# First version of a fused fp32 layernorm, cross-attention and dense-gated top-2 MoE FFN kernel in raw Bass with hand-placed semaphores

A Trainium2 kernel in raw Bass, reviewed for correctness before it was run.

## The reference

~~~python
import numpy as np
import jax
import jax.numpy as jnp
def _softmax(x, axis=-1):
    return jax.nn.softmax(x, axis=axis)
def _gelu(x):
    return jax.nn.gelu(x, approximate=True)
def _silu(x):
    return jax.nn.silu(x)
def _sigmoid(x):
    return jax.nn.sigmoid(x)
def _layernorm(x, axis=-1, eps=1e-05):
    m = jnp.mean(x, axis=axis, keepdims=True)
    v = jnp.var(x, axis=axis, keepdims=True)
    return (x - m) / jnp.sqrt(v + eps)
def _scatter_add(tgt, idx, src, axis=0):
    return tgt.at[idx].add(src)
def _segment_sum(src, seg, n):
    return jax.ops.segment_sum(src, seg, n)
kernel_name = 'mk_xattn_ffn_d1_seqx_r4_8e2e26'
def setup_inputs(seed: int=0):
    np.random.seed(seed)
    _w = jnp.asarray
    def _rec_inputs():
        import jax
        import jax.numpy as jnp
        _rk = jax.random.key(seed)
        x = -0.0003929 + 0.9999 * jax.random.normal(jax.random.fold_in(_rk, 1), (4, 512, 256), jnp.float32)
        _lenS = 512 - jax.random.randint(jax.random.fold_in(_rk, 7), (4,), 0, max(1, 512 // 4) + 1, jnp.int32)
        _lenS2 = 512 - jax.random.randint(jax.random.fold_in(_rk, 8), (4,), 0, max(1, 512 // 4) + 1, jnp.int32)
        _ctx_768P = jax.random.normal(jax.random.fold_in(_rk, 11), (4, 16, 192), jnp.float32)
        _ctx_768c = jax.random.dirichlet(jax.random.fold_in(_rk, 511), 0.3 * jnp.ones((16,), jnp.float32), (4, 512))
        _ctx_768t = jnp.einsum('bsk,bkd->bsd', _ctx_768c, _ctx_768P)
        _ctx_768t = _ctx_768t * jax.lax.rsqrt(jnp.mean(jnp.square(_ctx_768t)) + 1e-12) * 0.953939
        ctx_768 = -7.36909e-05 + 0.999899 * (_ctx_768t + 0.3 * jax.random.normal(jax.random.fold_in(_rk, 611), (4, 512, 192), jnp.float32))
        return (x, ctx_768)
    x, ctx_768 = _rec_inputs()
    def _L0_xattn_setup():
        import jax, jax.numpy as jnp
        import numpy as np
        IMG_DIM, TXT_DIM, HID = (256, 192, 256)
        B, LQ, LK = (8, 512, 512)
        key = jax.random.key(seed)
        ks = jax.random.split(key, 8)
        s_img = 1.0 / np.sqrt(IMG_DIM)
        s_txt = 1.0 / np.sqrt(TXT_DIM)
        return {'image_features': jax.random.normal(ks[0], (B, LQ, IMG_DIM), jnp.float32), 'text_features': jax.random.normal(ks[1], (B, LK, TXT_DIM), jnp.float32), 'Wq': jax.random.uniform(ks[2], (IMG_DIM, HID), jnp.float32, -s_img, s_img), 'bq': jax.random.uniform(ks[3], (HID,), jnp.float32, -s_img, s_img), 'Wk': jax.random.uniform(ks[4], (TXT_DIM, HID), jnp.float32, -s_txt, s_txt), 'bk': jax.random.uniform(ks[5], (HID,), jnp.float32, -s_txt, s_txt), 'Wv': jax.random.uniform(ks[6], (TXT_DIM, HID), jnp.float32, -s_txt, s_txt), 'bv': jax.random.uniform(ks[7], (HID,), jnp.float32, -s_txt, s_txt)}
    _L0_xattn_all = _L0_xattn_setup()
    _L0_xattn_in = {k: v for k, v in _L0_xattn_all.items() if k in ('Wq', 'bq', 'Wk', 'bk', 'Wv', 'bv')}
    del _L0_xattn_all
    def _L0_ffn_setup():
        import jax, jax.numpy as jnp
        import numpy as np
        B, S, H, M, E, K = (4, 512, 256, 1024, 8, 2)
        key = jax.random.key(seed)
        ks = jax.random.split(key, 6)
        x = jax.random.normal(ks[0], (B, S, H), dtype=jnp.float32)
        Wr = jax.random.normal(ks[1], (E, H), dtype=jnp.float32) * (1.0 / np.sqrt(H))
        W1 = jax.random.normal(ks[2], (E, M, H), dtype=jnp.float32) * np.sqrt(2.0 / (H + M))
        b1 = jax.random.normal(ks[3], (E, M), dtype=jnp.float32) * 1e-06
        W2 = jax.random.normal(ks[4], (E, H, M), dtype=jnp.float32) * np.sqrt(2.0 / (H + M))
        b2 = jax.random.normal(ks[5], (E, H), dtype=jnp.float32) * 1e-06
        return {'x': x, 'Wr': Wr, 'W1': W1, 'b1': b1, 'W2': W2, 'b2': b2}
    _L0_ffn_all = _L0_ffn_setup()
    _L0_ffn_in = {k: v for k, v in _L0_ffn_all.items() if k in ('Wr', 'W1', 'b1', 'W2', 'b2')}
    del _L0_ffn_all
    return {'x': x, 'ctx_768': ctx_768, 'L0_xattn_Wq': _L0_xattn_in['Wq'], 'L0_xattn_bq': _L0_xattn_in['bq'], 'L0_xattn_Wk': _L0_xattn_in['Wk'], 'L0_xattn_bk': _L0_xattn_in['bk'], 'L0_xattn_Wv': _L0_xattn_in['Wv'], 'L0_xattn_bv': _L0_xattn_in['bv'], 'L0_ffn_Wr': _L0_ffn_in['Wr'], 'L0_ffn_W1': _L0_ffn_in['W1'], 'L0_ffn_b1': _L0_ffn_in['b1'], 'L0_ffn_W2': _L0_ffn_in['W2'], 'L0_ffn_b2': _L0_ffn_in['b2']}
def reference(x, ctx_768, L0_xattn_Wq, L0_xattn_bq, L0_xattn_Wk, L0_xattn_bk, L0_xattn_Wv, L0_xattn_bv, L0_ffn_Wr, L0_ffn_W1, L0_ffn_b1, L0_ffn_W2, L0_ffn_b2):
    import jax
    import jax.numpy as jnp
    def _L0_xattn_ref(image_features, text_features, Wq, bq, Wk, bk, Wv, bv):
        import jax, jax.numpy as jnp
        import numpy as np
        IMG_DIM, TXT_DIM, HID = (256, 192, 256)
        B, LQ, LK = (8, 512, 512)
        query = jnp.einsum('bqi,ih->bqh', image_features, Wq) + bq
        key = jnp.einsum('bkt,th->bkh', text_features, Wk) + bk
        value = jnp.einsum('bkt,th->bkh', text_features, Wv) + bv
        scale = 1.0 / jnp.sqrt(jnp.asarray(HID, query.dtype))
        scores = jnp.einsum('bqh,bkh->bqk', query, key) * scale
        weights = jax.nn.softmax(scores, axis=-1)
        attended = jnp.einsum('bqk,bkh->bqh', weights, value)
        return attended
    def _L0_ffn_ref(x, Wr, W1, b1, W2, b2):
        import jax, jax.numpy as jnp
        import numpy as np
        B, S, H, M, E, K = (4, 512, 256, 1024, 8, 2)
        logits = jnp.einsum('bsh,eh->bse', x, Wr)
        probs = jax.nn.softmax(logits, axis=-1)
        top_v, top_i = jax.lax.top_k(probs, K)
        top_v = top_v / jnp.sum(top_v, axis=-1, keepdims=True)
        out = jnp.zeros_like(x)
        for e in range(E):
            w_e = jnp.sum(jnp.where(top_i == e, top_v, 0.0), axis=-1)
            h = jnp.einsum('bsh,mh->bsm', x, W1[e]) + b1[e]
            h = jax.nn.gelu(h, approximate=False)
            y = jnp.einsum('bsm,hm->bsh', h, W2[e]) + b2[e]
            out = out + y * w_e[..., None]
        return out
    x = x + _L0_xattn_ref(_layernorm(x, axis=-1), ctx_768, L0_xattn_Wq, L0_xattn_bq, L0_xattn_Wk, L0_xattn_bk, L0_xattn_Wv, L0_xattn_bv)
    x = x + _L0_ffn_ref(_layernorm(x, axis=-1), L0_ffn_Wr, L0_ffn_W1, L0_ffn_b1, L0_ffn_W2, L0_ffn_b2)
    return x
_drawn_inputs = setup_inputs
def setup_inputs(seed=0):
    import zlib
    import numpy as np
    out = dict(_drawn_inputs(seed))
    spreads = {}
    factors = {'L0_xattn_bq': 4.631, 'L0_xattn_bk': 8.0, 'L0_ffn_b1': 8.0, 'L0_ffn_b2': 8.0}
    for name, (base, spread) in spreads.items():
        noise = np.random.default_rng([zlib.crc32(name.encode()), seed]).standard_normal(out[name].shape)
        drawn = base * np.exp(spread * noise) if base else spread * noise
        out[name] = jnp.asarray(drawn.astype(out[name].dtype))
    for name, factor in factors.items():
        out[name] = (out[name] * factor).astype(out[name].dtype)
    return out
~~~

## The kernel

A first version; none has passed the check yet.

The kernel computes the whole block on one core: layernorm, cross-attention with residual, second layernorm, top-2 routing, then all eight experts accumulated under their gates. Five engine programs run concurrently and are ordered only by explicit semaphores. Projections share two PSUM banks, one drained by ScalarE and one by VectorE, following a use list from `projection_order()`. The value bias is folded into the residual, because softmax weights sum to one, and `rstd` comes from a GpSimd power so that ScalarE's tables are left alone.

~~~python
from contextlib import ExitStack
import concourse.bass as bass
from concourse import mybir
F32 = mybir.dt.float32
ALU = mybir.AluOpType
ACT = mybir.ActivationFunctionType
AX = mybir.AxisListType
P = 128
B, LQ, D = 4, 512, 256
LK, TXT = 512, 192
E, M = 8, 1024
EPS = 1e-5
SCALE = float(D) ** -0.5
QT = LQ // P
KT = LK // P
NT = B * QT
DC = D // P
MC = M // P
TXT2 = TXT - P
def projection_order():
    order = []
    def keys_values(b):
        order.extend([("k", b, 0), ("k", b, 1)] + [("v", b, t) for t in range(KT)])
    def queries(b):
        order.extend([("xt", b, 0), ("xt", b, 1), ("q", b, 0), ("q", b, 1)])
    def route(b):
        order.extend([("x2t", b, 0), ("x2t", b, 1), ("logits", b, 0), ("none", b, 0)])
    for b in range(B):
        keys_values(b)
        if b:
            route(b - 1)
        queries(b)
    route(B - 1)
    return {use: n for n, use in enumerate(order)}
def build(nc, x, ctxT, Wq, bq, Wk, bk, Wv, bv, WrT, W1T, b1, W2T, b2, out):
    uses = projection_order()
    with ExitStack() as ctx:
        def sb(name, shape, dt=F32):
            return ctx.enter_context(nc.sbuf_tensor(name, shape, dt))
        def psum(name, shape, dt=F32):
            return ctx.enter_context(nc.psum_tensor(name, shape, dt))
        def sem(name):
            return ctx.enter_context(nc.semaphore(name))
        ident = sb("ident", [P, P])
        zero = sb("zero", [P, P])
        wq_sb = sb("wq_sb", [P, DC, D])
        wk_sb = sb("wk_sb", [P, 2, D])
        wv_sb = sb("wv_sb", [P, 2, D])
        wr_sb = sb("wr_sb", [P, DC, E])
        bq_sb = sb("bq_sb", [P, DC])
        bqs_sb = sb("bqs_sb", [P, DC])
        bk_sb = sb("bk_sb", [P, DC])
        bv_sb = sb("bv_sb", [P, D])
        half = sb("half", [P, NT])
        rank8 = sb("rank8", [P, QT, E])
        x_sb = sb("x_sb", [P, 2, QT, D])
        ctx_sb = sb("ctx_sb", [P, 2, 2, LK])
        xn = sb("xn", [P, QT, D])
        xnT = sb("xnT", [P, DC, LQ])
        kT = sb("kT", [P, DC, LK])
        qT = sb("qT", [P, DC, LQ])
        v_sb = sb("v_sb", [P, KT, D])
        probs = sb("probs", [P, 2, LK])
        probsT = sb("probsT", [P, 2, KT, P])
        xbv = sb("xbv", [P, QT, D])
        stats = sb("stats", [P, 2, NT, 6])
        mv = sb("mv", [P, 2, NT, 2])
        vare = sb("vare", [P, 2, NT])
        rstd = sb("rstd", [P, 2, NT])
        negmax = sb("negmax", [P, NT])
        rowsum = sb("rowsum", [P, NT])
        rowinv = sb("rowinv", [P, NT])
        acc = sb("acc", [P, NT, D])
        xn2 = sb("xn2", [P, QT, D])
        x2T = sb("x2T", [P, DC, NT * P])
        lg = sb("lg", [P, NT, E])
        ez = sb("ez", [P, NT, E])
        rt = sb("rt", [P, 8, QT, E])
        rc = sb("rc", [P, 12, QT])
        gates = sb("gates", [P, NT, E])
        w1_sb = sb("w1_sb", [P, 2, DC, M])
        w2_sb = sb("w2_sb", [P, 2, MC, D])
        b1_sb = sb("b1_sb", [P, E, MC])
        b2_sb = sb("b2_sb", [P, E, D])
        g_sb = sb("g_sb", [P, MC, LQ])
        yt = sb("yt", [P, 2, D])
        proj = [psum(f"proj{i}", [P, 512]) for i in range(2)]
        s_ps = [psum(f"s_ps{i}", [P, 512]) for i in range(2)]
        t_ps = [psum(f"t_ps{i}", [P, 512]) for i in range(2)]
        o_ps = [psum(f"o_ps{i}", [P, 512]) for i in range(2)]
        w_in = sem("w_in"); b_in = sem("b_in")
        x_in = [sem(f"x_in{i}") for i in range(2)]
        ctx_in = [sem(f"ctx_in{i}") for i in range(2)]
        consts = sem("consts"); bqs_ready = sem("bqs_ready")
        proj_full = sem("proj_full")
        proj_free = [sem("proj_free_act"), sem("proj_free_dve")]
        ln_var = sem("ln_var"); ln_rstd = sem("ln_rstd"); xn_ready = sem("xn_ready")
        ln2_var = sem("ln2_var"); ln2_rstd = sem("ln2_rstd"); xn2_ready = sem("xn2_ready")
        xbv_ready = sem("xbv_ready")
        s_full = sem("s_full"); max_ready = sem("max_ready"); p_ready = sem("p_ready")
        t_full = sem("t_full"); pt_ready = [sem("pt_act"), sem("pt_dve")]
        o_full = sem("o_full"); x2_ready = sem("x2_ready")
        lz_ready = sem("lz_ready"); ez_ready = sem("ez_ready")
        chain = sem("chain"); pchain = sem("pchain")
        w1_in = [sem(f"w1_in{i}") for i in range(2)]
        h_full = sem("h_full"); g_ready = sem("g_ready")
        y_full = sem("y_full"); y_added = sem("y_added")
        stored = sem("stored")
        block = ctx.enter_context(nc.Block())
        @block.sync
        def _(sp):
            for t, a in ((wk_sb, Wk), (wv_sb, Wv)):
                sp.dma_start(t[:, 0, :], a[0:P, :]).then_inc(w_in, 16)
                sp.dma_start(t[0:TXT2, 1, :], a[P:TXT, :]).then_inc(w_in, 16)
            for b in range(B):
                if b >= 2:
                    sp.wait_ge(proj_full, uses["v", b - 2, KT - 1] + 1)
                    sp.wait_ge(xn_ready, b - 1)
                    sp.wait_ge(xbv_ready, b - 1)
                sp.dma_start(ctx_sb[:, b % 2, 0, :], ctxT[b, 0:P, :]).then_inc(ctx_in[b % 2], 16)
                sp.dma_start(ctx_sb[0:TXT2, b % 2, 1, :], ctxT[b, P:TXT, :]).then_inc(ctx_in[b % 2], 16)
                sp.dma_start(x_sb[:, b % 2, :, :], x[b].rearrange("(t p) d -> p t d", p=P)).then_inc(x_in[b % 2], 16)
                if b == 0:
                    sp.dma_start(wq_sb[:], Wq.rearrange("(c p) n -> p c n", p=P)).then_inc(w_in, 16)
                    sp.dma_start(wr_sb[:], WrT.rearrange("(c p) n -> p c n", p=P)).then_inc(w_in, 16)
            for e in range(E):
                if e >= 2:
                    sp.wait_ge(y_full, (e - 1) * NT)
                sp.dma_start(w1_sb[:, e % 2, :, :], W1T[e].rearrange("(c p) m -> p c m", p=P)).then_inc(w1_in[e % 2], 16)
                sp.dma_start(w2_sb[:, e % 2, :, :], W2T[e].rearrange("(c p) d -> p c d", p=P)).then_inc(w1_in[e % 2], 16)
            sp.wait_ge(y_added, E * NT)
            sp.dma_start(out.rearrange("(t p) d -> p t d", p=P), acc[:]).then_inc(stored, 16)
            sp.wait_ge(stored, 16)
        @block.gpsimd
        def _(pool):
            nc.gpsimd.memset(zero[:], 0.0).then_inc(pchain, 1)
            nc.gpsimd.memset(half[:], -0.5).then_inc(consts, 1)
            pool.wait_ge(pchain, 1)
            nc.gpsimd.affine_select(out=ident[:], in_=zero[:], compare_op=ALU.not_equal, fill=1.0, base=0,
                                    pattern=[[-1, P]], channel_multiplier=1).then_inc(consts, 1)
            nc.gpsimd.iota(rank8[:], pattern=[[0, QT], [-1, E]], base=E, channel_multiplier=0,
                           allow_small_or_imprecise_dtypes=True).then_inc(consts, 1)
            pool.dma_start(bq_sb[:], bq).then_inc(b_in, 16)
            pool.dma_start(bk_sb[:], bk).then_inc(b_in, 16)
            pool.dma_start(bv_sb[:], bv.partition_broadcast(P)).then_inc(b_in, 16)
            pool.dma_start(b1_sb[:], b1).then_inc(b_in, 16)
            pool.dma_start(b2_sb[:], b2.partition_broadcast(P)).then_inc(b_in, 16)
            pool.wait_ge(b_in, 80)
            pool.wait_ge(consts, 3)
            def rsqrt(which, b, var, done):
                pool.wait_ge(var, b + 1)
                nc.gpsimd.tensor_tensor(rstd[:, which, b * QT:(b + 1) * QT], vare[:, which, b * QT:(b + 1) * QT],
                                        half[:, b * QT:(b + 1) * QT], ALU.pow).then_inc(done, 1)
            rsqrt(0, 0, ln_var, ln_rstd)
            for b in range(B):
                pool.wait_ge(x_in[b % 2], 16 * (b // 2 + 1))
                if b:
                    pool.wait_ge(x2_ready, QT * b)
                for q in range(QT):
                    i = nc.gpsimd.tensor_tensor(xbv[:, q, :], x_sb[:, b % 2, q, :], bv_sb[:], ALU.add)
                i.then_inc(xbv_ready, 1)
                if b + 1 < B:
                    rsqrt(0, b + 1, ln_var, ln_rstd)
                rsqrt(1, b, ln2_var, ln2_rstd)
        @block.tensor
        def _(pe):
            pe.wait_ge(consts, 3)
            pe.wait_ge(w_in, 96)
            def begin(use):
                n = uses[use]
                if n >= 2:
                    pe.wait_ge(proj_free[n % 2], n // 2)
                return proj[n % 2]
            def keys_values(b):
                pe.wait_ge(ctx_in[b % 2], 32 * (b // 2 + 1))
                rows = [P, TXT2]
                for c in range(DC):
                    bank = begin(("k", b, c))
                    for t in range(2):
                        i = nc.tensor.matmul(bank[:, 0:LK], wk_sb[0:rows[t], t, c * P:(c + 1) * P],
                                             ctx_sb[0:rows[t], b % 2, t, :], start=(t == 0), stop=(t == 1))
                    i.then_inc(proj_full, 1)
                for k in range(KT):
                    bank = begin(("v", b, k))
                    for t in range(2):
                        i = nc.tensor.matmul(bank[:, 0:D], ctx_sb[0:rows[t], b % 2, t, k * P:(k + 1) * P],
                                             wv_sb[0:rows[t], t, :], start=(t == 0), stop=(t == 1))
                    i.then_inc(proj_full, 1)
            def transposed(name, b, src, ready):
                pe.wait_ge(ready, b + 1)
                for c in range(DC):
                    bank = begin((name, b, c))
                    for q in range(QT):
                        i = nc.tensor.transpose(bank[:, q * P:(q + 1) * P], src[:, q, c * P:(c + 1) * P], ident[:])
                    i.then_inc(proj_full, 1)
            def queries(b):
                transposed("xt", b, xn, xn_ready)
                pe.wait_ge(proj_free[0], uses["xt", b, 0] // 2 + 1)
                pe.wait_ge(proj_free[1], uses["xt", b, 1] // 2 + 1)
                for c in range(DC):
                    bank = begin(("q", b, c))
                    for t in range(DC):
                        i = nc.tensor.matmul(bank[:, 0:LQ], wq_sb[:, t, c * P:(c + 1) * P], xnT[:, t, :],
                                             start=(t == 0), stop=(t == DC - 1))
                    i.then_inc(proj_full, 1)
            def scores(b, q):
                n = QT * b + q
                if q == 0:
                    pe.wait_ge(proj_free[0], uses["q", b, 0] // 2 + 1)
                    pe.wait_ge(proj_free[1], uses["q", b, 1] // 2 + 1)
                if n >= 2:
                    pe.wait_ge(p_ready, n - 1)
                for c in range(DC):
                    i = nc.tensor.matmul(s_ps[n % 2][:, 0:LK], qT[:, c, q * P:(q + 1) * P], kT[:, c, :],
                                         start=(c == 0), stop=(c == DC - 1))
                i.then_inc(s_full, 1)
            def turn(b, q):
                n = QT * b + q
                pe.wait_ge(p_ready, n + 1)
                if n >= 2:
                    pe.wait_ge(pt_ready[n % 2], n // 2)
                for k in range(KT):
                    i = nc.tensor.transpose(t_ps[n % 2][:, k * P:(k + 1) * P], probs[:, n % 2, k * P:(k + 1) * P], ident[:])
                i.then_inc(t_full, 1)
            def attend(b, q):
                n = QT * b + q
                pe.wait_ge(pt_ready[n % 2], n // 2 + 1)
                if n >= 2:
                    pe.wait_ge(x2_ready, n - 1)
                for k in range(KT):
                    i = nc.tensor.matmul(o_ps[n % 2][:, 0:D], probsT[:, n % 2, k, :], v_sb[:, k, :],
                                         start=(k == 0), stop=(k == KT - 1))
                i.then_inc(o_full, 1)
            def route(b):
                transposed("x2t", b, xn2, xn2_ready)
                bank = begin(("logits", b, 0))
                pe.wait_ge(proj_free[0], uses["x2t", b, 0] // 2 + 1)
                pe.wait_ge(proj_free[1], uses["x2t", b, 1] // 2 + 1)
                for q in range(QT):
                    for c in range(DC):
                        i = nc.tensor.matmul(bank[:, q * E:(q + 1) * E], x2T[:, c, (QT * b + q) * P:(QT * b + q + 1) * P],
                                             wr_sb[:, c, :], start=(c == 0), stop=(c == DC - 1))
                i.then_inc(proj_full, 2)
            for b in range(B):
                keys_values(b)
                if b:
                    route(b - 1)
                queries(b)
                scores(b, 0)
                scores(b, 1)
                for q in range(QT):
                    turn(b, q)
                    if q + 2 < QT:
                        scores(b, q + 2)
                    attend(b, q)
            route(B - 1)
            for e in range(E):
                pe.wait_ge(w1_in[e % 2], 32 * (e // 2 + 1))
                for b in range(B):
                    for m in range(MC):
                        n = (e * B + b) * MC + m
                        if n >= 2:
                            pe.wait_ge(g_ready, n - 1)
                        else:
                            pe.wait_ge(proj_free[1], uses["x2t", B - 1, 1] // 2 + 2)
                        for c in range(DC):
                            i = nc.tensor.matmul(s_ps[n % 2][:, 0:LQ], w1_sb[:, e % 2, c, m * P:(m + 1) * P],
                                                 x2T[:, c, b * LQ:(b + 1) * LQ], start=(c == 0), stop=(c == DC - 1))
                        i.then_inc(h_full, 1)
                    pe.wait_ge(g_ready, (e * B + b + 1) * MC)
                    for q in range(QT):
                        n = (e * B + b) * QT + q
                        if n >= 2:
                            pe.wait_ge(y_added, n - 1)
                        for m in range(MC):
                            i = nc.tensor.matmul(o_ps[n % 2][:, 0:D], g_sb[:, m, q * P:(q + 1) * P], w2_sb[:, e % 2, m, :],
                                                 start=(m == 0), stop=(m == MC - 1))
                        i.then_inc(y_full, 1)
        @block.scalar
        def _(act):
            act.wait_ge(b_in, 80)
            act.wait_ge(bqs_ready, 1)
            def take(use, out_ap, in_ap, bias=None, scale=1.0):
                n = uses[use]
                act.wait_ge(proj_full, n + 1)
                if bias is None:
                    nc.scalar.activation(out_ap, in_ap, ACT.Copy, scale=scale).then_inc(proj_free[0], 1)
                else:
                    nc.scalar.activation(out_ap, in_ap, ACT.Identity, bias=bias, scale=scale).then_inc(proj_free[0], 1)
            def soft(b, q):
                n = QT * b + q
                act.wait_ge(max_ready, n + 1)
                if n >= 2:
                    act.wait_ge(t_full, n - 1)
                nc.scalar.activation(probs[:, n % 2, :], s_ps[n % 2][:, 0:LK], ACT.Exp, bias=negmax[:, n:n + 1],
                                     accum_out=rowsum[:, n:n + 1]).then_inc(p_ready, 1)
            def take_turned(b, q):
                n = QT * b + q
                act.wait_ge(t_full, n + 1)
                if n >= 2:
                    act.wait_ge(o_full, n - 1)
                nc.scalar.activation(probsT[:, 0, :, :].rearrange("p a b -> p (a b)"), t_ps[0][:], ACT.Copy).then_inc(pt_ready[0], 1)
            def route(b):
                take(("x2t", b, 0), x2T[:, 0, b * LQ:(b + 1) * LQ], proj[0][:])
                take(("logits", b, 0), lg[:, b * QT:(b + 1) * QT, :].rearrange("p a b -> p (a b)"), proj[0][:, 0:QT * E])
                act.wait_ge(lz_ready, b + 1)
                nc.scalar.activation(ez[:, b * QT:(b + 1) * QT, :], rt[:, 0, :, :], ACT.Exp).then_inc(ez_ready, 1)
            for b in range(B):
                take(("k", b, 0), kT[:, 0, :], proj[0][:, 0:LK], bias=bk_sb[:, 0:1])
                take(("v", b, 0), v_sb[:, 0, :], proj[0][:, 0:D])
                take(("v", b, 2), v_sb[:, 2, :], proj[0][:, 0:D])
                if b:
                    route(b - 1)
                take(("xt", b, 0), xnT[:, 0, :], proj[0][:])
                take(("q", b, 0), qT[:, 0, :], proj[0][:], bias=bqs_sb[:, 0:1], scale=SCALE)
                soft(b, 0)
                soft(b, 1)
                take_turned(b, 0)
                soft(b, 2)
                soft(b, 3)
                take_turned(b, 2)
            route(B - 1)
            for e in range(E):
                for b in range(B):
                    if e + b:
                        act.wait_ge(y_full, (e * B + b) * QT)
                    for m in range(MC):
                        n = (e * B + b) * MC + m
                        act.wait_ge(h_full, n + 1)
                        nc.scalar.activation(g_sb[:, m, :], s_ps[n % 2][:, 0:LQ], ACT.Gelu,
                                             bias=b1_sb[:, e, m:m + 1]).then_inc(g_ready, 1)
        @block.vector
        def _(dve):
            steps = [0]
            def link(ins):
                steps[0] += 1
                ins.then_inc(chain, 1)
                dve.wait_ge(chain, steps[0])
            dve.wait_ge(b_in, 80)
            nc.vector.tensor_scalar(bqs_sb[:], bq_sb[:], SCALE, None, ALU.mult).then_inc(bqs_ready, 1)
            dve.wait_ge(consts, 3)
            def take(use, out_ap, in_ap, *ops):
                n = uses[use]
                dve.wait_ge(proj_full, n + 1)
                if ops:
                    nc.vector.tensor_scalar(out_ap, in_ap, *ops).then_inc(proj_free[1], 1)
                else:
                    nc.vector.tensor_copy(out_ap, in_ap).then_inc(proj_free[1], 1)
            def moments(which, n, src):
                link(nc.vector.bn_stats(stats[:, which, n, :], src))
                link(nc.vector.bn_aggr(mv[:, which, n, :], stats[:, which, n, :]))
            def variance(which, b, done):
                s = slice(QT * b, QT * (b + 1))
                nc.vector.tensor_scalar(vare[:, which, s], mv[:, which, s, 1], EPS, None, ALU.add).then_inc(done, 1)
            def normal(which, b, q, dst, src):
                n = QT * b + q
                return nc.vector.tensor_scalar(dst, src, mv[:, which, n, 0:1], rstd[:, which, n:n + 1],
                                               ALU.subtract, ALU.mult)
            def ln1_moments(b):
                dve.wait_ge(x_in[b % 2], 16 * (b // 2 + 1))
                for q in range(QT):
                    moments(0, QT * b + q, x_sb[:, b % 2, q, :])
                variance(0, b, ln_var)
            def ln1_apply(b):
                dve.wait_ge(ln_rstd, b + 1)
                if b:
                    dve.wait_ge(proj_full, uses["xt", b - 1, 1] + 1)
                for q in range(QT):
                    i = normal(0, b, q, xn[:, q, :], x_sb[:, b % 2, q, :])
                i.then_inc(xn_ready, 1)
            def ln2_apply(b):
                dve.wait_ge(ln2_rstd, b + 1)
                if b:
                    dve.wait_ge(proj_full, uses["x2t", b - 1, 1] + 1)
                for q in range(QT):
                    i = normal(1, b, q, xn2[:, q, :], acc[:, QT * b + q, :])
                i.then_inc(xn2_ready, 1)
            def row_max(b, q):
                n = QT * b + q
                dve.wait_ge(s_full, n + 1)
                nc.vector.tensor_reduce(negmax[:, n:n + 1], s_ps[n % 2][:, 0:LK], AX.X, ALU.max,
                                        negate=True).then_inc(max_ready, 1)
            def take_turned(b, q):
                n = QT * b + q
                dve.wait_ge(t_full, n + 1)
                if n >= 2:
                    dve.wait_ge(o_full, n - 1)
                nc.vector.tensor_copy(probsT[:, 1, :, :].rearrange("p a b -> p (a b)"), t_ps[1][:]).then_inc(pt_ready[1], 1)
            def residual(b, q):
                n = QT * b + q
                dve.wait_ge(p_ready, n + 1)
                link(nc.vector.reciprocal(rowinv[:, n:n + 1], rowsum[:, n:n + 1]))
                dve.wait_ge(o_full, n + 1)
                if q == 0:
                    dve.wait_ge(xbv_ready, b + 1)
                nc.vector.scalar_tensor_tensor(out=acc[:, n, :], in0=o_ps[n % 2][:, 0:D], scalar=rowinv[:, n:n + 1],
                                               in1=xbv[:, q, :], op0=ALU.mult, op1=ALU.add).then_inc(x2_ready, 1)
                dve.wait_ge(x2_ready, n + 1)
                moments(1, n, acc[:, n, :])
            def wide(a):
                return a.unsqueeze(2).to_broadcast([P, QT, E])
            def route(b):
                s = slice(QT * b, QT * (b + 1))
                take(("x2t", b, 1), x2T[:, 1, b * LQ:(b + 1) * LQ], proj[1][:])
                dve.wait_ge(proj_free[0], uses["logits", b, 0] // 2 + 1)
                link(nc.vector.tensor_reduce(rc[:, 0, :], lg[:, s, :], AX.X, ALU.max))
                nc.vector.tensor_tensor(rt[:, 0, :, :], lg[:, s, :], wide(rc[:, 0, :]), ALU.subtract).then_inc(lz_ready, 1)
                dve.wait_ge(ez_ready, b + 1)
                link(nc.vector.tensor_reduce(rc[:, 1, :], ez[:, s, :], AX.X, ALU.add))
                link(nc.vector.reciprocal(rc[:, 2, :], rc[:, 1, :]))
                link(nc.vector.tensor_tensor(rt[:, 1, :, :], ez[:, s, :], wide(rc[:, 2, :]), ALU.mult))
                link(nc.vector.tensor_reduce(rc[:, 3, :], rt[:, 1, :, :], AX.X, ALU.max))
                link(nc.vector.tensor_tensor(rt[:, 2, :, :], rt[:, 1, :, :], wide(rc[:, 3, :]), ALU.is_equal))
                link(nc.vector.tensor_tensor(rt[:, 2, :, :], rt[:, 2, :, :], rank8[:], ALU.mult))
                link(nc.vector.tensor_reduce(rc[:, 4, :], rt[:, 2, :, :], AX.X, ALU.max))
                link(nc.vector.tensor_tensor(rt[:, 3, :, :], rank8[:], wide(rc[:, 4, :]), ALU.is_equal))
                link(nc.vector.scalar_tensor_tensor(out=rt[:, 4, :, :], in0=rt[:, 3, :, :], scalar=-2.0,
                                                    in1=rt[:, 1, :, :], op0=ALU.mult, op1=ALU.add))
                link(nc.vector.tensor_reduce(rc[:, 5, :], rt[:, 4, :, :], AX.X, ALU.max))
                link(nc.vector.tensor_tensor(rt[:, 5, :, :], rt[:, 4, :, :], wide(rc[:, 5, :]), ALU.is_equal))
                link(nc.vector.tensor_tensor(rt[:, 5, :, :], rt[:, 5, :, :], rank8[:], ALU.mult))
                link(nc.vector.tensor_reduce(rc[:, 6, :], rt[:, 5, :, :], AX.X, ALU.max))
                link(nc.vector.tensor_tensor(rt[:, 6, :, :], rank8[:], wide(rc[:, 6, :]), ALU.is_equal))
                link(nc.vector.tensor_tensor(rc[:, 7, :], rc[:, 3, :], rc[:, 5, :], ALU.add))
                link(nc.vector.reciprocal(rc[:, 8, :], rc[:, 7, :]))
                link(nc.vector.tensor_tensor(rc[:, 9, :], rc[:, 3, :], rc[:, 8, :], ALU.mult))
                link(nc.vector.tensor_tensor(rc[:, 10, :], rc[:, 5, :], rc[:, 8, :], ALU.mult))
                link(nc.vector.tensor_tensor(rt[:, 3, :, :], rt[:, 3, :, :], wide(rc[:, 9, :]), ALU.mult))
                link(nc.vector.tensor_tensor(rt[:, 6, :, :], rt[:, 6, :, :], wide(rc[:, 10, :]), ALU.mult))
                link(nc.vector.tensor_tensor(gates[:, s, :], rt[:, 3, :, :], rt[:, 6, :, :], ALU.add))
                dve.wait_ge(proj_full, uses["none", b, 0] + 1)
                nc.vector.tensor_copy(rc[:, 11, :], rc[:, 0, :]).then_inc(proj_free[1], 1)
            ln1_moments(0)
            ln1_apply(0)
            for b in range(B):
                take(("k", b, 1), kT[:, 1, :], proj[1][:, 0:LK], bk_sb[:, 1:2], None, ALU.add)
                take(("v", b, 1), v_sb[:, 1, :], proj[1][:, 0:D])
                if b:
                    ln2_apply(b - 1)
                take(("v", b, 3), v_sb[:, 3, :], proj[1][:, 0:D])
                if b:
                    route(b - 1)
                take(("xt", b, 1), xnT[:, 1, :], proj[1][:])
                take(("q", b, 1), qT[:, 1, :], proj[1][:], bq_sb[:, 1:2], SCALE, ALU.add, ALU.mult)
                row_max(b, 0)
                row_max(b, 1)
                row_max(b, 2)
                residual(b, 0)
                take_turned(b, 1)
                row_max(b, 3)
                residual(b, 1)
                residual(b, 2)
                if b + 1 < B:
                    ln1_moments(b + 1)
                take_turned(b, 3)
                residual(b, 3)
                variance(1, b, ln2_var)
                if b + 1 < B:
                    ln1_apply(b + 1)
            ln2_apply(B - 1)
            route(B - 1)
            for e in range(E):
                for b in range(B):
                    for q in range(QT):
                        n = (e * B + b) * QT + q
                        t = QT * b + q
                        dve.wait_ge(y_full, n + 1)
                        link(nc.vector.tensor_tensor(yt[:, n % 2, :], o_ps[n % 2][:, 0:D], b2_sb[:, e, :], ALU.add))
                        nc.vector.scalar_tensor_tensor(out=acc[:, t, :], in0=yt[:, n % 2, :], scalar=gates[:, t, e:e + 1],
                                                       in1=acc[:, t, :], op0=ALU.mult, op1=ALU.add).then_inc(y_added, 1)
def kernel(x, ctx_768, L0_xattn_Wq, L0_xattn_bq, L0_xattn_Wk, L0_xattn_bk, L0_xattn_Wv, L0_xattn_bv,
           L0_ffn_Wr, L0_ffn_W1, L0_ffn_b1, L0_ffn_W2, L0_ffn_b2):
    import numpy as np
    from concourse import bacc
    from concourse.bass_utils import run_bass_kernel_spmd
    def lay(a, *axes):
        a = np.asarray(a)
        return np.ascontiguousarray(a.transpose(*axes) if axes else a)
    arrays = {
        "x": lay(x),
        "ctxT": lay(ctx_768, 0, 2, 1),
        "Wq": lay(L0_xattn_Wq),
        "bq": lay(np.asarray(L0_xattn_bq).reshape(DC, P), 1, 0),
        "Wk": lay(L0_xattn_Wk),
        "bk": lay(np.asarray(L0_xattn_bk).reshape(DC, P), 1, 0),
        "Wv": lay(L0_xattn_Wv),
        "bv": lay(L0_xattn_bv),
        "WrT": lay(L0_ffn_Wr, 1, 0),
        "W1T": lay(L0_ffn_W1, 0, 2, 1),
        "b1": lay(np.asarray(L0_ffn_b1).reshape(E, MC, P), 2, 0, 1),
        "W2T": lay(L0_ffn_W2, 0, 2, 1),
        "b2": lay(L0_ffn_b2),
    }
    nc = bacc.Bacc("TRN2", target_bir_lowering=False, num_devices=1)
    args = [nc.dram_tensor(n, a.shape, mybir.dt.from_np(a.dtype), kind="ExternalInput").ap() for n, a in arrays.items()]
    out = nc.dram_tensor("out", (NT * P, D), F32, kind="ExternalOutput").ap()
    build(nc, *args, out)
    r = run_bass_kernel_spmd(nc, [arrays], core_ids=[0])
    return r.results[0]["out"].reshape(B, LQ, D)
~~~

## The check

The check is the build for the chip, then a run in the instruction-level simulator with its race detector on. The run must end, and the outputs must be finite and agree with the reference within bounds. The ways it can end:

A. it passes
B. a data race: two accesses to the same memory (SBUF, PSUM or DRAM) that nothing orders, a PSUM bank conflict among them
C. a semaphore race: a wait that different increments can meet, or an increment or clear that is not ordered with a wait and can change what the wait sees
D. deadlock or hang: instructions wait on each other for ever, whether the build finds the cycle, the simulator stops, or the run times out
E. NaN or inf turns up in an output or on the way
F. wrong values: finite, but they differ from the reference by more than the check allows
G. a read of memory that was never written or still holds another tile's data, or an access out of bounds
H. the build refuses the kernel: no space, an operand or instruction that the hardware rules do not allow, or a check of the builder such as low-precision accumulation
I. the chip stops the program with an error

## The review, before the run

**Projection banks.** `projection_order()` yields 56 uses. Even ones go to `proj[0]`, freed by ScalarE; odd ones go to `proj[1]`, freed by VectorE. `begin` waits `proj_free[n % 2] >= n // 2`, which is exactly the number of earlier uses of that bank.

For b=1 the list runs k 10–11, v 12–15, x2t 16–17, logits 18, none 19. The logits group does `i.then_inc(proj_full, 2)`, taking 18 to 20, so ScalarE's wait for 19 and VectorE's wait for 20 both pass. VectorE's dummy copy of `rc[:, 0, :]` pays the `none` increment. VectorE frees 5·4 + 2·4 = 28, which matches the FFN's opening wait of 53//2 + 2 = 28.

**PSUM.** The four pairs of 2 KiB tensors fill the eight banks.
- `s_ps`: VectorE reads, then ScalarE reads (`max_ready`). PE rewrites after `p_ready >= n - 1`.
- `t_ps`: guarded by `pt_ready[n % 2] >= n // 2`.
- `o_ps`: guarded by `x2_ready` or `y_added >= n - 1`. At the FFN start, `xn2_ready` in the last route already follows every residual.
- Logits accumulate four groups in one bank, but each group closes before the next start clears the bits. By the Trainium skill's PSUM page only bits are cleared, so finished columns keep their data.

**Attention pipeline.** PE runs scores 0, 1, turn 0, scores 2, attend 0, turn 1, scores 3, attend 1, and so on.
- VectorE's early `row_max(b, 2)` needs only `scores(b, 2)`, which needs soft 0. `row_max(b, 3)` comes after `take_turned(b, 1)`, while `scores(b, 3)` itself waits only for soft 1. No cycle arises.
- `probs` reuse waits `t_full >= n - 1`. `probsT` reuse waits `o_full >= n - 1`.
- `kT`, `qT`, `v_sb` and `xnT` are rewritten only after a later `proj_full`, which follows PE's old reads in its in-order stream.

**Layernorm and GpSimd.** GpSimd runs xbv(b), rsqrt(0, b+1), rsqrt(1, b). VectorE raises `ln_var` before `ln2_var` in each trip, so the order agrees. `xbv` is overwritten only after `x2_ready >= QT * b`. RAW pairs on VectorE go through `link` or an explicit semaphore wait.

**DMA counts.** `w_in` is 6·16 = 96 and `b_in` is 5·16 = 80. `ctx_in` and `w1_in` get 32 per use and `x_in` gets 16. The b=2 reload waits on `proj_full`, `xn_ready` and `xbv_ready`, so every waiter on the old count and every reader of the slot has finished. Weight slots wait `y_full >= (e - 1) * NT`.

**FFN.** `g_sb` rewrite waits `y_full >= (e*B+b)*QT`. PE's y waits `g_ready >= (e*B+b+1)*MC`. The final store waits `y_added` at 128. All counts agree.

**Layouts and reads.** `kT`, `qT` and `x2T` hold features on partitions; `v_sb` and the logits hold tokens. `ctx_sb` and weight tails are read only at `0:TXT2`. `bq`, `bk` and `b1` are laid out per partition by the host. Tensors total roughly 155 KiB per partition, inside the usable space.

**Numerics.** Scores are scaled once on both halves: ScalarE uses `bqs_sb` with `scale=SCALE`; VectorE adds `bq_sb`, then multiplies. Routing breaks ties to the lowest index through `rank8`. The -2 offset puts the winner below every other probability. Gelu is the exact form, as in the reference. A second/third near-tie could flip an expert, but fp32 differences near 1e-6 over 2048 tokens make that unlikely.

**Least trusted.** Two operand rules cannot be closed from the code. One is the matmul's `then_inc(proj_full, 2)`, since the Trainium skill's overview says compute semaphores increment by 1. The other is `ALU.pow` in a GpSimd `tensor_tensor`. If either is refused, the build stops. Counts, slots and orderings all close.

A 0.72, B 0.05, C 0.03, D 0.02, E 0.01, F 0.05, G 0.02, H 0.09, I 0.01

Forecast: A

## The result

The version passed the check.

## Why

The build, the race detector and the comparison all accepted the version. The reasons below are read from the code. No run with a part left out is shown, so every slip named here is not run.

**Shared projection banks.** `begin` waits `pe.wait_ge(proj_free[n % 2], n // 2)`, and n // 2 is the number of earlier uses of that bank. The numbering survives the empty `("none", b, 0)` use because two lines pay for it. PE does `i.then_inc(proj_full, 2)`, and VectorE ends its route with `nc.vector.tensor_copy(rc[:, 11, :], rc[:, 0, :]).then_inc(proj_free[1], 1)`.

Suppose that increment were 1 in the b=1 trip. The logits are use 18, so `proj_full` would stand at 19 after them and at 21 after the two `xt` transposes. In `queries`, PE next waits for `proj_free[1]` to reach 21 // 2 + 1 = 11 before it issues the q matmuls. VectorE's `take(("xt", b, 1), ...)` would supply the eleventh increment, but it waits for `proj_full` 22, which only the first q group would bring. Each would wait for the other.

**Attention pipeline.** Each double buffer waits on the consumer two tiles back.
- `scores` waits `p_ready` n-1. ScalarE's `Exp` read comes after VectorE's `tensor_reduce` through `max_ready`, so that one count covers both readers of the bank.
- `soft` waits `t_full` n-1 for `probs`.
- `take_turned` waits `o_full` n-1 for `probsT`.
- `attend` waits `x2_ready` n-1 for `o_ps`.

These waits state the order directly. In this interleaving other waits imply it as well: before `scores` for tile n, an earlier `turn` on PE has already waited for `p_ready` n-1. So lowering one threshold to n-2 need not give a race here, but the order would then rest on the interleaving alone.

The program orders also fit. VectorE runs `take_turned(b, 1)` before `row_max(b, 3)`. PE issues `scores(b, 3)` after turn 1 and before attend 1.

**FFN.** The `y_added` n-1 wait guards the PSUM bank. It also guards `yt[:, n % 2, :]`: VectorE writes the slot for tile n+2 only after `y_full` n+3, and PE issued that group only after `y_added` reached n+1. The same chain orders the next expert's update of an `acc` tile after the previous one. `g_sb` is rewritten only after `act.wait_ge(y_full, (e * B + b) * QT)`.

**Slots filled by DMA.** The b=2 load waits on `proj_full`, `xn_ready` and `xbv_ready`, which cover the readers on PE, VectorE and GpSimd. Without the `xbv_ready` wait, GpSimd could still be reading `x_sb`. `x_in` and `ctx_in` have one semaphore per slot, so the next batch's increments do not fill an earlier wait, and the slot's own next load is held back by the waits above.

**Same-engine dependences.** In layernorm and routing, `link` puts a wait after each VectorE result that the next VectorE instruction reads. In `residual`, VectorE waits on its own `x2_ready` before `moments` reads `acc`. Where the consumer is on another engine, `lz_ready`, `ln_var` and similar semaphores serve instead.

**Uninitialised bytes.** Partitions past `TXT2` in the second block of `wk_sb`, `wv_sb` and `ctx_sb` are never written. The matmuls slice `0:rows[t]`, so they are never read.

**Numerics.** Both halves of `qT` are scaled once, bias included. ScalarE uses `bqs_sb` with `scale=SCALE`; VectorE adds `bq_sb` and then multiplies. Swapping in `bq_sb` on the ScalarE half would leave that half's bias 16 times too large.

**Not settled.** The pass shows that `then_inc(proj_full, 2)` and `ALU.pow` on GpSimd were accepted here. It does not show how far the outputs were from the bounds, nor how close any token's second and third experts came to trading places.

## On a chip

The simulator pass does not show that ScalarE's `Exp` and `Gelu` tables on a chip give the same values. The Trainium skill's page "ScalarE: Activation LUTs" reports `exp` off by up to 165 ULP, and routing compares probabilities built from it, so a near-tie could choose another expert. Nothing shown covers the accuracy of GpSimd's `ALU.pow` on a chip, nor any run on one.

## The review in hindsight

The forecast was right. The deciding step was to number the projection uses and follow the double increment: "taking 18 to 20, so ScalarE's wait for 19 and VectorE's wait for 20 both pass", checked again by 28 VectorE frees against the FFN's opening wait of 28. Walking PE's order against VectorE's early `row_max` calls closed the deadlock question in the attention loop.

The two doubts it left open, the increment by 2 and `ALU.pow`, were fairly held at a small chance, because the code alone could not close them; the build accepted both.

One step was thinner than the rest. The remark that "fp32 differences near 1e-6 over 2048 tokens" make an expert flip unlikely gives a figure without deriving it, and no gap between second and third probabilities was estimated.

The review also did not spell out what orders `yt` and the next expert's `acc` update. It covered them only with "All counts agree"; the chain through `y_added` and `y_full` does close both.

## What to carry to other kernels

When several engines share a numbered list of buffer uses, write the list out and check that every entry, empty ones included, is paid on both the full and the free semaphore. For each double buffer, check that the wait names the consumer two tiles back, then walk each engine's program order beside the others for a cycle. Where one wait guards several buffers, as `y_added` does here, list them all before changing its threshold.
